# A change to a kernel

A Trainium2 kernel in raw Bass. Each change is traced through the code before it is run; then its result is given, and at the end why.

## The inputs

From the reference program:

~~~python
kernel_name = 'mk_flamingo_gated_d2_seqx_r4_3dc5e5'
~~~

The reference program's inputs, by name, type and shape:

~~~text
x: float32 [8, 256, 512]
ctx_2048: float32 [8, 256, 512]
_lenS2: int32 [8]
g_xattn: float32 [2]
g_ffn: float32 [2]
L0_ffn_gate_w: float32 [512, 32]
L0_ffn_w_gate: float32 [32, 512, 192]
L0_ffn_w_up: float32 [32, 512, 192]
L0_ffn_w_down: float32 [32, 192, 512]
L1_xattn_w_q: float32 [512, 512]
L1_xattn_b_q: float32 [512]
L1_xattn_w_k: float32 [512, 512]
L1_xattn_b_k: float32 [512]
L1_xattn_w_v: float32 [512, 512]
L1_xattn_b_v: float32 [512]
L1_xattn_w_k_img: float32 [512, 512]
L1_xattn_b_k_img: float32 [512]
L1_xattn_w_v_img: float32 [512, 512]
L1_xattn_b_v_img: float32 [512]
L1_xattn_w_o: float32 [512, 512]
L1_xattn_b_o: float32 [512]
L1_xattn_g_q: float32 [512]
L1_xattn_g_k: float32 [512]
L1_xattn_g_k_img: float32 [512]
L1_ffn_weight: float32 [512, 512]
L1_ffn_bias: float32 [512]
~~~

## The kernel

This version passes the check below. Parts that the changes do not touch are left out, as marked.

~~~python
import numpy as np
from contextlib import ExitStack
import concourse.bass as bass
from concourse import mybir
F32 = mybir.dt.float32
F16 = mybir.dt.float16
BF16 = mybir.dt.bfloat16
I32 = mybir.dt.int32
ALU = mybir.AluOpType
ACT = mybir.ActivationFunctionType
AX = mybir.AxisListType.X
P = 128
B, S, H = 8, 256, 512
T = B * S
QT = S // P
HC = H // P
NH, D = 16, 32
E, FI, TOPK = 32, 192, 8
CAP = 2 * (T * TOPK // E)
TPE = CAP // P
BPE = T // P
NONE = E * BPE
MT = T * TOPK // P + E
ROW = H + E
GU = 2 * FI
WEXP = HC * GU + 2 * H
NR, NW, NY = 2, 4, 4
AHEAD = 4
SENT = 6
LAST_ADDS = 4
BY_ACT = (1, 3, 5)
CLEAR = 8
LN_EPS, RMS_EPS, TERN_EPS = 1e-5, 1e-6, 1e-10
MASKED = -1e30
SC_N = 2.0**10
SC_C = 2.0**8
SC_W = 2.0**8
SC_Q, SC_K = 2.0**4, 2.0**11
SC_H = 2.0**6
SC_A = 2.0**8
ROUND = 1.5 * 2.0**23
ORDER = (2, 3, 0, 1)
STEPS = QT * NH // 2
class Chain:
    def __init__(self, eng, sem, per_batch):
        self.eng, self.sem, self.per = eng, sem, per_batch
        self.base, self.n = 0, 0
    def batch(self, b):
        self.base, self.n = b * self.per, 0
    def mark(self, ins):
        ins.then_inc(self.sem, 1)
        self.n += 1
    def settle(self):
        self.eng.wait_ge(self.sem, self.base + self.n)
    def link(self, ins):
        self.mark(ins)
        self.settle()
    def end(self, name):
        assert self.n == self.per, (name, self.n, self.per)
def broadcast_rows(ap, n):
    return bass.AP(ap.tensor, ap.offset, [[0, n], [1, ap.shape[-1]]])
def rep(ap, n, at):
    dims = [list(d) for d in ap.ap]
    dims.insert(at, [0, n])
    return bass.AP(ap.tensor, ap.offset, dims)
def keep_warm(nc, bank, id16, n):
    for _ in range(n):
        nc.tensor.matmul(bank[:, :], id16[:], rep(id16[:], 4, 1), start=True, stop=True)
class Batch:
    def __init__(self, n, par, half):
        self.n, self.par, self.half = n, par, half
    def next(self):
        return Batch(self.n + 1, 1 - self.par, self.half + self.par)
    def prev(self):
        return Batch(self.n - 1, 1 - self.par, self.half - (1 - self.par))
def over_batches(first, body, last):
    first(Batch(0, 0, 0))
    for n in range(1, B - 1):
        body(Batch(n, n % 2, n // 2))
    last(Batch(B - 1, 1, (B - 1) // 2))
ORDER_PREP0 = ["ln", "c", "S0", "S1", "xn", "S2", "S3", "q", "S4", "S5", "S6", "S7"]
ORDER_POST0 = ["o0", "m0", "o1", "m1", "pw", "n0", "x0", "n1", "x1", "y0", "y1", "z0", "z1", "g", "ra", "rb", "ex"]
ORDER_POST0 += ["rc", "pos", "rd", "re", "rf", "rg"]
# ... lines 84 to 105 left out
        9: ["<P4", "<S2"], 10: ["S3", "P5"], 12: ["S4", "S5"], 13: ["S6", "S7"], 15: ["v"]},
    act={0: ["sc"], 1: ["T0"], 2: ["T1"], 4: ["sx"], 5: ["P0"], 6: ["P1", "T2"], 7: ["k0", "T3"], 8: ["k1", "P3"],
         9: ["P4"], 10: ["k2"], 11: ["k3"]},
    pool={5: ["xc"], 7: ["P1"], 11: ["P4"]},
    dve={0: ["sc"], 2: ["P0"], 4: ["xc", "P1", "xn"], 6: ["sx", "P2"], 7: ["k0", "P3"], 8: ["k1", "S0", "S1"],
         9: ["P4", "S2"], 10: ["S3", "r", "k2"], 11: ["P5"], 12: ["k3", "S4", "S5"], 13: ["S6", "S7"]})
POST1 = dict(
    pe={0: ["a0"], 1: ["a1"], 5: ["<c0", "c1"], 6: ["d0"], 8: ["d1"], 13: ["<g0", "g1"], 14: ["<h0"], 15: ["h1"]},
    act={1: ["b0"], 4: ["b1", "c0"], 5: ["c1"], 11: ["f0"], 13: ["f1", "g0", "g1"]},
    pool={10: ["d1"]},
    dve={0: ["a0"], 1: ["a1"], 3: ["b0"], 5: ["b1"], 7: ["d0"], 9: ["d1"], 11: ["e"], 12: ["f0"], 13: ["f1"],
         14: ["h0"], 15: ["h1"]})
POST_LAST1 = dict(
    pe={0: ["a0"], 1: ["a1"], 3: ["<c0", "c1"], 4: ["d0"], 5: ["d1"], 8: ["<g0", "g1"], 9: ["<h0", "h1"]},
    act={1: ["b0"], 2: ["b1"], 3: ["c0", "c1"], 7: ["f0", "f1"], 8: ["g0", "g1"]},
    pool={5: ["d1"]},
    dve={0: ["a0"], 1: ["a1"], 2: ["b0", "b1"], 4: ["d0"], 5: ["d1"], 6: ["e"], 7: ["f0", "f1"], 9: ["h0"], 10: ["h1"]})
FIRST_HALF = dict(
    pe={9: ["a0"], 12: ["<c0"], 13: ["<d0"]},
    act={11: ["b0"], 12: ["c0"]},
    pool={14: ["d0"]},
    dve={10: ["a0"], 11: ["b0"], 14: ["d0"]})
SECOND_HALF = dict(pe=["a1", "g0", "c1", "h0", "d1", "g1", "h1"], act=["f0", "b1", "g0", "c1", "f1", "g1"], pool=["d1"],
                   dve=["e0", "a1", "f0", "b1", "h0", "d1", "e1", "f1", "h1"])
IDLE_IN, IDLE_BEHIND = {4: 5}, {3: 5, 4: 2, 9: 5, 10: 2}
TABLES = dict(PREP0=PREP0, POST0=POST0, PREP1=PREP1, POST1=POST1)
def pieces(table, s):
    return [piece.lstrip("<") for piece in table.get(s, [])]
def in_order(table, order):
    found = [piece for s in table for piece in pieces(table, s)]
    return [piece for piece in order if piece in found]
def side_work(prep, post, do_prep, do_post):
    def side(s, early):
        todo = [(do_prep, piece) for piece in prep.get(s, [])]
        todo[1:1] = [(do_post, piece) for piece in post.get(s, [])]
        for do, piece in todo:
            if piece.startswith("<") == early:
                do(piece.lstrip("<"))
    return side
class Attention:
    def __init__(self, nc, sb, sem, bank, tag, causal, scale, v, id32, id16, idb, maskb):
        self.nc, self.causal, self.scale, self.v = nc, causal, scale, v
        self.id32, self.id16, self.idb, self.maskb = id32, id16, idb, maskb
        self.pS, self.pT, self.pO = bank[0:2], (bank[2:4] if causal else (bank[2],)), bank[4]
        self.banks = (bank[5], bank[7 if causal else 3])
        self.parts = sb(tag + "parts", [P, 2 * QT, NH, 4, D], F16)
        self.stack = sb(tag + "stack", [P, 2, 2, NH, S], F16)
        self.nmax = sb(tag + "nmax", [P, 4, 2])
        self.bias = sb(tag + "bias", [P, 4, 2])
        self.probs = sb(tag + "probs", [P, 2, 2, S])
        self.probsT = sb(tag + "probsT", [P, 2, 4 * P])
        self.sums = sb(tag + "sums", [P, 2, QT, NH])
        self.outT = sb(tag + "outT", [P, 2, QT, H])
        self.hi_ready, self.parts_ready = sem(tag + "hi_ready"), sem(tag + "parts_ready")
        self.stack_ps, self.stack_ready, self.stack_by_act = sem(tag + "stack_ps"), sem(tag + "stack_ready"), sem(tag + "stack_by_act")
        self.scores_made, self.max_made, self.bias_made = sem(tag + "scores"), sem(tag + "max"), sem(tag + "bias_s")
        self.probs_made, self.turned, self.probsT_made = sem(tag + "probs_s"), sem(tag + "turned"), sem(tag + "probsT_s")
        self.out_made, self.out_read = sem(tag + "out_made"), sem(tag + "out_read")
    def copied(self, n, k):
        if not self.causal:
            return self.stack_ready, 8 * n + k + 2
        if k in BY_ACT:
            return self.stack_by_act, len(BY_ACT) * n + BY_ACT.index(k) + 1
        rest = [i for i in range(8) if i not in BY_ACT]
        return self.stack_ready, len(rest) * n + rest.index(k) + 2
    def wait_stack(self, eng, n):
        eng.wait_ge(*self.copied(n, 5))
        eng.wait_ge(*self.copied(n, 7))
    def nk_of(self, s):
        return P if self.causal and s < STEPS // 2 else S
    def pe_scores(self, b, s):
        qt, nk = s // (STEPS // 2), self.nk_of(s)
        for u in range(2):
            h = 2 * (s % (STEPS // 2)) + u
            o = self.pS[s % 2][:, u * S : u * S + nk]
            last = self.nc.tensor.matmul(o, self.stack[:, b.par, 0, h, qt * P : (qt + 1) * P],
                                    self.stack[:, b.par, 1, h, 0:nk], start=True, stop=not self.causal)
            if self.causal:
                last = self.nc.tensor.matmul(self.pS[s % 2][:, u * S + qt * P : u * S + (qt + 1) * P], self.idb[:], self.maskb[:],
                                        start=False, stop=True)
        last.then_inc(self.scores_made, 1)
    def pe_pv(self, pe, b, s):
        qt, j = s // (STEPS // 2), s % (STEPS // 2)
        nkt = self.nk_of(s) // P
        pe.wait_ge(self.probsT_made, STEPS * b.n + s + 1)
        if j == 0:
            pe.wait_ge(self.out_read, 2 * b.n + qt + 1)
        for u in range(2):
            h = 2 * j + u
            r, g = h % 4, h // 4
            for kt in range(nkt):
                last = self.nc.tensor.matmul(self.pO[D * r : D * r + D, g * P : (g + 1) * P], self.v[:, b.par, kt, D * h : D * h + D],
                                        self.probsT[:, s % 2, (2 * kt + u) * P : (2 * kt + u + 1) * P],
                                        start=kt == 0, stop=kt == nkt - 1)
        if j == STEPS // 2 - 1:
            last.then_inc(self.out_made, 1)
    def pe_step(self, pe, b, s, more, before=True, between=None):
        nkt = self.nk_of(s) // P
        pe.wait_ge(self.probs_made, STEPS * b.n + s + 1)
        if s + 2 < STEPS:
            self.pe_scores(b, s + 2)
        elif more:
            if s + 2 == STEPS:
                self.wait_stack(pe, b.next().n)
            self.pe_scores(b.next(), s + 2 - STEPS)
        if len(self.pT) == 1 and not (isinstance(b.n, int) and b.n == 0 and s == 0):
            pe.wait_ge(self.probsT_made, STEPS * b.n + s)
        for kt in range(nkt):
            for u in range(2):
                last = self.nc.tensor.transpose(self.pT[s % len(self.pT)][:, (2 * kt + u) * P : (2 * kt + u + 1) * P],
                                           self.probs[:, s % 2, u, kt * P : (kt + 1) * P], self.id32[:])
        last.then_inc(self.turned, 1)
        if between:
            between()
        if s > 0:
            self.pe_pv(pe, b, s - 1)
        elif before:
            self.pe_pv(pe, b.prev(), STEPS - 1)
    def act_exp(self, act, b, s):
        qt, nk = s // (STEPS // 2), self.nk_of(s)
        act.wait_ge(self.bias_made, STEPS * b.n + s + 1)
        for u in range(2):
            h = 2 * (s % (STEPS // 2)) + u
            last = self.nc.scalar.activation(self.probs[:, s % 2, u, 0:nk], self.pS[s % 2][:, u * S : u * S + nk], ACT.Exp,
                                        bias=self.bias[:, s % 4, u : u + 1], scale=self.scale,
                                        accum_out=self.sums[:, b.par, qt, h : h + 1])
        last.then_inc(self.probs_made, 1)
    def act_step(self, act, b, s, more):
        if s + 1 < STEPS:
            self.act_exp(act, b, s + 1)
        elif more:
            self.act_exp(act, b.next(), 0)
        w = self.nk_of(s) // P * 2 * P
        act.wait_ge(self.turned, STEPS * b.n + s + 1)
        self.nc.scalar.activation(self.probsT[:, s % 2, 0:w], self.pT[s % len(self.pT)][:, 0:w], ACT.Copy).then_inc(self.probsT_made, 1)
        if self.causal and s == STEPS // 2:
            self.act_out(act, b, 0)
        if self.causal and s == 0 and b.n > 0:
            self.act_out(act, b.prev(), 1)
    def act_out(self, act, b, t):
        act.wait_ge(self.out_made, 2 * b.n + t + 1)
        self.nc.scalar.activation(self.outT[:, b.par, t, :], self.pO[:, :], ACT.Copy).then_inc(self.out_read, 1)
    def act_stack(self, act, b, k):
        j = ORDER[k // 2]
        act.wait_ge(self.stack_ps, 8 * b.n + k + 9)
        self.nc.scalar.activation(self.stack[:, b.par, j // QT, 8 * (k % 2) : 8 * (k % 2) + 8, (j % QT) * P : (j % QT + 1) * P],
                                  self.banks[k % len(self.banks)][:, :].bitcast(F16).rearrange("p (h q) -> p h q", h=8), ACT.Copy).then_inc(self.stack_by_act, 1)
    def dve_max(self, dve, b, s):
        nk = self.nk_of(s)
        dve.wait_ge(self.scores_made, STEPS * b.n + s + 1)
        v = self.pS[s % 2][:, :].rearrange("p (u k) -> p u k", u=2)[:, :, 0:nk]
        self.nc.vector.tensor_reduce(self.nmax[:, s % 4, :], v, AX, ALU.max).then_inc(self.max_made, 1)
        dve.wait_ge(self.max_made, STEPS * b.n + s + 1)
        self.nc.vector.tensor_scalar(self.bias[:, s % 4, :], self.nmax[:, s % 4, :], -self.scale, None, ALU.mult).then_inc(self.bias_made, 1)
    def dve_step(self, dve, b, s, more, before=True):
        if s + 2 < STEPS:
            self.dve_max(dve, b, s + 2)
        elif more:
            self.dve_max(dve, b.next(), s + 2 - STEPS)
        if s == STEPS // 2 and not self.causal:
            self.dve_out(dve, b, 0)
        if s == 0 and before and not self.causal:
            self.dve_out(dve, b.prev(), 1)
    def dve_out(self, dve, b, t):
        dve.wait_ge(self.out_made, 2 * b.n + t + 1)
        self.nc.vector.tensor_copy(self.outT[:, b.par, t, :], self.pO[:, :]).then_inc(self.out_read, 1)
    def part(self, j, which):
        return self.parts[:, j, :, which * (2 if j < QT else 1), :]
    def act_hi(self, act, b, i, src, scale):
        act.wait_ge(self.stack_ps, 8 * b.n + 2 * i + 2)
        self.nc.scalar.activation(self.part(ORDER[i], 0), src.rearrange("p (h d) -> p h d", d=D), ACT.Copy, scale=scale)\
          .then_inc(self.hi_ready, 1)
    def dve_lo(self, dve, b, i, src, scale, chain):
        j = ORDER[i]
        dve.wait_ge(self.hi_ready, 4 * b.n + i + 1)
        chain.link(self.nc.vector.scalar_tensor_tensor(self.part(j, 1), src.rearrange("p (h d) -> p h d", d=D), scale,
                                                       self.part(j, 0), ALU.mult, ALU.subtract))
        if j < QT:
            dup, of = self.parts[:, j, :, 1:4:2, :], self.parts[:, j, :, 0:4:2, :]
        else:
            dup, of = self.parts[:, j, :, 2:4, :], self.parts[:, j, :, 0:2, :]
        self.nc.vector.tensor_copy(dup, of).then_inc(self.parts_ready, 1)
    def pe_stack(self, pe, b, k):
        j = ORDER[k // 2]
        pe.wait_ge(self.parts_ready, 4 * b.n + k // 2 + 1)
        n, before = b.n - (k < 2), (k - 2) % 8
        if n >= 0:
            pe.wait_ge(*self.copied(n, before))
        o = self.banks[k % len(self.banks)][:, :].bitcast(F16)
        for u in range(8):
            last = self.nc.tensor.transpose(o[:, u * P : (u + 1) * P],
                                            self.parts[:, j, 8 * (k % 2) + u, :, :].rearrange("p a d -> p (a d)"), self.id16[:])
        last.then_inc(self.stack_ps, 1)
    def dve_stack(self, dve, b, k):
        j = ORDER[k // 2]
        dve.wait_ge(self.stack_ps, 8 * b.n + k + 9)
        self.nc.vector.tensor_copy(self.stack[:, b.par, j // QT, 8 * (k % 2) : 8 * (k % 2) + 8, (j % QT) * P : (j % QT + 1) * P],
                                   self.banks[k % len(self.banks)][:, :].bitcast(F16).rearrange("p (h q) -> p h q", h=8)).then_inc(self.stack_ready, 1)
class Shared:
    def __init__(self, nc, es):
        def sb(name, shape, dt=F32):
            return es.enter_context(nc.sbuf_tensor(name, shape, dt))
        def dram(name, shape, dt=F32):
            return nc.dram_tensor(name, shape, dt, kind="Internal").ap()
# ... lines 310 to 326 left out
        self.bank = [es.enter_context(nc.psum_tensor(f"bank{i}", [P, 512], F32)) for i in range(8)]
# ... lines 328 to 334 left out
        self.vecs_in, self.ctx_in = es.enter_context(nc.semaphore("vecs_in")), es.enter_context(nc.semaphore("ctx_in"))
        self.y_added = [es.enter_context(nc.semaphore(f"y_added{t}")) for t in range(QT)]
        self.y_out = [es.enter_context(nc.semaphore(f"y_out{i}")) for i in range(NY)]
        self.odd_added = [es.enter_context(nc.semaphore(f"odd_added{t}")) for t in range(QT)]
    def gather(self, nc, to, n, t, k, add):
        ix = bass.IndirectOffsetOnAxis(ap=self.slot_ix[:, QT * n + t, k : k + 1], axis=0)
        if add:
            return nc.gpsimd.indirect_dma_start(to, None, self.y_tiles[0 : (MT + 1 - k) * P, :], ix, compute_op=ALU.add)
        return nc.gpsimd.indirect_dma_start(to, None, self.y_tiles[0 : (MT + 1 - k) * P, :], ix)
# ... lines 344 to 356 left out
    def add_rows(self, nc, pool, n, i):
        turn, t = divmod(i, QT)
        done = TOPK * n + turn - TOPK // 2
        pool.wait_ge(self.y_added[t], 16 * done)
        self.gather(nc, self.xs[:, QT * n + t, :], n, t, TOPK - 1 - turn, True).then_inc(self.y_added[t], 16)
class Plan:
    def __init__(self, nc, es):
        def sb(name, shape, dt=F32):
            return es.enter_context(nc.sbuf_tensor(name, shape, dt))
        def sem(name):
            return es.enter_context(nc.semaphore(name))
# ... lines 368 to 391 left out
    def send_last(self, nc, shared, i):
        k, t = TOPK - 1 - i // QT, i % QT
        nc.gpsimd.indirect_dma_start(shared.x_slots, bass.IndirectOffsetOnAxis(ap=shared.slot_ix[:, QT * (B - 1) + t, k : k + 1], axis=0),
                                     shared.xe[:, (B - 1) % 2, t, :], None,
                                     bounds_check=NONE * P - 1, oob_is_err=False).then_inc(self.last_sent[k], 16)
    def clear(self, sp, shared, e):
        row = sp.value_load(self.t_free[0:1, e : e + 1], min_val=0, max_val=NONE * P)
        sp.dma_start(shared.x_slots[bass.ds(row, P), :], shared.blank[:, :]).then_inc(self.cleared[e // 4], 16)
def layer0(nc, shared, plan, proj, x, ctx, g_xattn, g_ffn, gate_w, w_experts, mats, ternary):
    es = ExitStack()
    with es:
        def sb(name, shape, dt=F32):
            return es.enter_context(nc.sbuf_tensor(name, shape, dt))
        def sem(name):
            return es.enter_context(nc.semaphore(name))
        def sems(name, n):
            return [sem(f"{name}{i}") for i in range(n)]
# ... lines 409 to 455 left out
        N_CONST, FIRST_SEND = 21, 10
        stage = at.parts[:, :, :, :, :].rearrange("p j h a d -> p (j h a d)").bitcast(F32)[:, 0 : HC * H]
        bX, bGU, bHT = bank[0:2], bank[2:4], bank[4:6]
        TAB_FREE, TAB_X, TAB_DVE, TAB_MOVE = 1, 19, 29, 33
        PREP, POST = TABLES["PREP0"], TABLES["POST0"]
        READ, COPIED = ["o0", "o1", "g", "pos"], ["x0", "x1"]
        M_POST = 6
        def pe_prep0(pe, b, piece):
            at.pe_stack(pe, b, int(piece[1]))
        def act_prep0(act, b, piece):
            if piece == "q":
                for t in range(QT):
                    act.wait_ge(xn_ready, QT * b.n + t + 1)
                    at.act_hi(act, b, QT + t, xn[:, t, :], SC_N)
            if piece[0] == "S":
                at.act_stack(act, b, int(piece[1]))
            if piece == "c":
                act.wait_ge(c_loaded[b.par], 16 * b.half + 16)
                for t in range(QT):
                    at.act_hi(act, b, t, cbuf[:, b.par, t, :], SC_C)
        def pool_prep0(pool, b, piece):
            if piece == "ln":
                pool.wait_ge(x_var, b.n + 1)
                nc.gpsimd.tensor_tensor(rstd[:, 0, :], mv[:, 0, :, 1], neghalf[:, 0:QT], ALU.pow).then_inc(x_rstd, 1)
# ... lines 480 to 537 left out
        def part_of(b, t, k):
            return xe[:, b.par, t, 0:H].bitcast(F16)[:, k * H : (k + 1) * H]
        def act_post0(act, b, piece):
# ... lines 541 to 543 left out
            elif piece[0] == "y":
                t = int(piece[1])
                act.wait_ge(xe_norm, QT * b.n + t + 1)
                if t == 0 and b.n >= 2:
                    act.wait_ge(xe_sent[b.par], 16 * QT * TOPK * b.half)
                nc.scalar.activation(part_of(b, t, 0), xen[:, t, :], ACT.Copy, scale=SC_N).then_inc(xe_hi, 1)
            else:
                t = int(piece[1])
                act.wait_ge(post_ps, M_POST * b.n + 3 + t)
                nc.scalar.activation(xeT[:, t, :], mPost[:, :], ACT.Copy).then_inc(post_copied, 1)
        def pool_post0(pool, b, piece):
            pool.wait_ge(p_var, b.n + 1)
            nc.gpsimd.tensor_tensor(rstd[:, 1, :], mv[:, 1, :, 1], neghalf[:, 0:QT], ALU.pow).then_inc(p_rstd, 1)
        def pool_send(pool, b, k):
            if k == 0:
                pool.wait_ge(xe_lo, QT * b.n + QT)
                pool.wait_ge(xe_full, b.n + 1)
                pool.wait_ge(slots_ready, b.n + 1)
                pool.sem_inc(pool_post, 1)
            t = k // TOPK
            nc.gpsimd.indirect_dma_start(shared.x_slots, bass.IndirectOffsetOnAxis(ap=slot_ix[:, QT * b.n + t, k % TOPK : k % TOPK + 1], axis=0),
                                         xe[:, b.par, t, :], None,
                                         bounds_check=NONE * P - 1, oob_is_err=False).then_inc(xe_sent[b.par], 16)
        K_POST0 = 22
        def dve_post0(dve, b, piece, chain):
            def mine(t):
                return xs[:, bass.ds(QT * b.n + t, 1), :].rearrange("p a h -> p (a h)") if not isinstance(b.n, int) else xs[:, QT * b.n + t, :]
            t = int(piece[1]) if piece[1:].isdigit() else 0
            if piece[0] == "o":
# ... lines 573 to 595 left out
            elif piece == "ra":
# ... lines 597 to 600 left out
                for t in range(QT):
                    chain.mark(nc.vector.max(top[:, t, :], lg[:, t, :]))
            elif piece == "rb":
                chain.settle()
# ... lines 605 to 617 left out
            elif piece == "rd":
                dve.wait_ge(gate_exp, b.n + 1)
                chain.link(nc.vector.tensor_tensor(ex[:, :, :], ex[:, :, :], chosen[:, :, :], ALU.mult))
                chain.link(nc.vector.tensor_reduce(ws[:, :], ex[:, :, :], AX, ALU.add))
                chain.link(nc.vector.tensor_scalar(ws[:, :], ws[:, :], SC_H * SC_W, None, ALU.mult))
                chain.mark(nc.vector.reciprocal(ws[:, :], ws[:, :]))
# ... lines 624 to 633 left out
            elif piece == "rg":
                chain.settle()
                dve.sem_inc(dve_held, 1)
                for t in range(QT):
                    chain.mark(nc.vector.max(k8[:, t, :], key[:, t, :]))
                chain.settle()
                nc.vector.tensor_scalar(slot_ix[:, QT * b.n : QT * b.n + QT, :], k8[:, :, :], -1.0, None, ALU.add).then_inc(slots_ready, 1)
                chain.end("post0")
        @block.sync
        def _(sp):
# ... lines 644 to 648 left out
            def load(b):
                bi = b.n if isinstance(b.n, int) else bass.ds(b.n, 1)
                src = (lambda v: v[b.n]) if isinstance(b.n, int) else (lambda v: v[bass.ds(b.n, 1)].rearrange("a p t h -> p (a t) h"))
                sp.dma_start(xs[:, bass.ds(QT * b.n, QT), :], src(xv)).then_inc(x_loaded[b.par], 16)
                sp.dma_start(cbuf[:, b.par, :, :], src(cv)).then_inc(c_loaded[b.par], 16)
            def body(b):
                sp.wait_ge(at.out_made, 2 * b.prev().n + 2)
                load(b.next())
# ... lines 657 to 661 left out
            def weights_of(b):
                if b.n in (2, 3):
                    sp.dma_start(plan.raw[:, b.n - 2, :], w_experts[b.n - 2]).then_inc(plan.first_in[b.n - 2], 16)
# ... lines 665 to 675 left out
            def const(ins):
                ins.then_inc(consts, 1)
                n[0] += 1
                pool.wait_ge(consts, n[0])
            def select(m, op, fill, base, step, mult):
                const(g.affine_select(out=m, in_=m, compare_op=op, fill=fill, base=base, pattern=[[step, m.shape[-1]]],
                                      channel_multiplier=mult))
# ... lines 683 to 706 left out
            def send_next():
                n, k = divmod(sends[0], SENDS)
                pool_send(pool, Batch(n, n % 2, n // 2), k)
                sends[0] += 1
            def body(b, prep, post):
                for s in range(STEPS):
                    for piece in pieces(POST["pool"], s) if post else []:
                        pool_post0(pool, b.prev(), piece)
                    for piece in pieces(PREP["pool"], s) if prep else []:
                        pool_prep0(pool, b.next(), piece)
                    ready = SENDS * (b.n - 1 + (s >= FIRST_SEND))
                    if sends[0] < ready:
                        pool.wait_ge(at.probs_made, STEPS * b.n + s + 1)
                        send_next()
# ... lines 721 to 744 left out
        def _(act):
# ... lines 746 to 752 left out
            def body(b, prep, post, more):
                for s in range(STEPS):
                    at.act_step(act, b, s, more)
                    for piece in pieces(POST["act"], s) if post else []:
                        act_post0(act, b.prev(), piece)
                    for piece in pieces(PREP["act"], s) if prep else []:
                        act_prep0(act, b.next(), piece)
# ... lines 760 to 765 left out
            for c in range(HC):
                nc.scalar.activation(proj.ternary[:, c * H : (c + 1) * H], stage[:, c * H : (c + 1) * H], ACT.Abs,
                                     accum_out=plan.absum[:, c : c + 1]).then_inc(plan.abs_made, 1)
        def tables(dve):
            v, chain = nc.vector, Chain(dve, plan.tab, 0)
            dve.wait_ge(plan.tab_ps, 1)
            row_e, row_f, row_w, row_n, row_a, row_b, row_c = plan.rows
            row_u, row_x = row_c, row_f
            chain.mark(v.scalar_tensor_tensor(plan.t_free[:, :], bHT[1][0:1, 0:E], float(CAP), shared.first_free[:, :], ALU.min, ALU.add))
            chain.link(v.tensor_copy(plan.counts[:, :], bX[0][0:E, 0:1]))
            chain.link(v.tensor_scalar(plan.over[:, :], shared.thr[:, :], plan.counts[:, 0:1], None, ALU.is_lt))
            chain.link(v.tensor_reduce(plan.tiles[:, :], plan.over[:, :], AX, ALU.add))
            chain.mark(v.tensor_scalar(plan.tiles16[:, :], plan.tiles[:, :], 1.0, None, ALU.add))
            assert chain.n == 5
# ... lines 780 to 819 left out
        def _(dve):
# ... lines 821 to 833 left out
            def body(b, do_prep, do_post, more):
                for s in range(STEPS):
                    at.dve_step(dve, b, s, more, before=do_post)
                    for piece in pieces(POST["dve"], s) if do_post else []:
                        dve_post0(dve, b.prev(), piece, post)
                    for piece in pieces(PREP["dve"], s) if do_prep else []:
                        dve_prep0(dve, b.next(), piece, prep)
# ... lines 841 to 843 left out
            def ternary_scale():
                v, c, sc = nc.vector, Chain(dve, plan.tern, 0), proj.scale
                dve.wait_ge(plan.abs_ps, 1)
                c.link(v.tensor_reduce(sc[:, 0:1], bank[7][:, 0:HC], AX, ALU.add))
                c.link(v.tensor_scalar(sc[:, 0:1], sc[:, 0:1], 1.0 / (H * H), None, ALU.mult))
                c.mark(v.tensor_scalar(sc[:, 3:4], sc[:, 0:1], 1.0 / SC_N, None, ALU.mult))
                c.link(v.tensor_scalar(sc[:, 1:2], sc[:, 0:1], TERN_EPS, None, ALU.add))
                c.link(v.reciprocal(sc[:, 2:3], sc[:, 1:2]))
# ... lines 852 to 866 left out
            def body(b, prep, post, more):
                side = side_work(PREP["pe"] if prep else {}, POST["pe"] if post else {},
                                 lambda piece: pe_prep0(pe, b.next(), piece), lambda piece: pe_post0(pe, b.prev(), piece))
                for s in range(STEPS):
                    at.pe_step(pe, b, s, more, before=post, between=lambda: side(s, True))
                    idle = at.pT[(s + 1) % 2]
                    keep_warm(nc, idle, id16, IDLE_IN.get(s, 0) if post else 0)
                    side(s, False)
                    keep_warm(nc, idle, id16, IDLE_BEHIND.get(s, 0) if post else 0)
# ... lines 876 to 899 left out
class Projections:
    def __init__(self, nc, es):
        def sb(name, shape, dt=F32):
            return es.enter_context(nc.sbuf_tensor(name, shape, dt))
        self.w_hi = sb("w_hi", [P, 4, HC * H], F16)
        self.w_lo = sb("w_lo", [P, 4, HC * H], F16)
        self.ternary = sb("ternary", [P, HC * H], F16)
        self.scale = sb("scale", [P, 4])
class Tile:
    def __init__(self, n, place, oct):
        self.n, self.place, self.oct = n, place, oct
    def at(self, d):
        q, place = divmod(self.place + d, 8)
        return Tile(self.n + d, place, self.oct + q)
    def exists(self):
        return not isinstance(self.n, int) or 0 <= self.n < MT
    def column(self):
        return slice(self.n, self.n + 1) if isinstance(self.n, int) else bass.ds(self.n, 1)
def over_tiles(eng, step, turn=8, first=5, last=3):
    for t in range(first):
        step(Tile(t, t % 8, t // 8))
    with eng.Fori(0, (MT - last - first) // turn) as i:
        for k in range(turn):
            q, place = divmod(first + k, 8)
            step(Tile(turn * i + first + k, place, i + q))
    for t in range(MT - last, MT):
        step(Tile(t, t % 8, t // 8))
def experts(nc, shared, plan, proj, w_experts, mats, ternary, ctx, vecs):
    es = ExitStack()
    with es:
        def sb(name, shape, dt=F32):
            return es.enter_context(nc.sbuf_tensor(name, shape, dt))
        def sem(name):
            return es.enter_context(nc.semaphore(name))
        def sems(name, n):
            return [sem(f"{name}{i}") for i in range(n)]
# ... lines 936 to 958 left out
        def _(sp):
            x_blocks = shared.x_slots.rearrange("(n p) h -> n p h", p=P)
            y_blocks = shared.y_tiles[P : (MT + 1) * P, :].rearrange("(n p) h -> n p h", p=P)
            def load(t):
                block = sp.value_load(t_x[0:1, t.column()], min_val=0, max_val=NONE)
                sp.dma_start(xg[:, t.place, :], x_blocks[bass.ds(block, 1)].rearrange("a p h -> p (a h)")).then_inc(x_in[t.place], 16)
            def store(t):
                sp.wait_ge(y_ready, t.n + 1)
                sp.dma_start(y_blocks[bass.ds(t.n, 1)].rearrange("a p h -> p (a h)"), ysb[:, t.place % NY, :]).then_inc(y_out[t.place % NY], 16)
            def first_rows(t):
                sp.wait_ge(plan.last_sent[TOPK - 1 - t], 16 * QT)
# ... lines 970 to 975 left out
            def step(t):
                if t.at(-4).exists():
                    store(t.at(-4))
                if t.at(AHEAD).exists():
                    if isinstance(t.n, int) and t.n + AHEAD < E and (t.n + AHEAD) % 4 == 0:
                        sp.wait_ge(cleared[(t.n + AHEAD) // 4], 64)
                    if isinstance(t.n, int) and t.n + AHEAD < TOPK:
                        first_rows(t.n + AHEAD)
                    load(t.at(AHEAD))
                if isinstance(t.n, int) and t.n + CLEAR < E:
                    plan.clear(sp, shared, t.n + CLEAR)
                if isinstance(t.n, int) and 0 <= t.n - (E - 8) < 7:
                    k = t.n - (E - 8)
                    sp.dma_start(shared.vec[:, k, :], broadcast_rows(vecs[k], P)).then_inc(shared.vecs_in, 16)
                if isinstance(t.n, int) and t.n == E:
                    sp.dma_start(shared.cbuf1[:, :, :], ctx.rearrange("b (t p) h -> b p t h", p=P)[0]).then_inc(shared.ctx_in, 16)
            over_tiles(sp, step, first=E + AHEAD, last=AHEAD)
# ... lines 993 to 995 left out
        def _(pool):
            def load(e):
                if e >= NR:
                    pool.wait_ge(weights_ready, e - NR + 1)
                pool.dma_start(raw[:, e % NR, :], w_experts[e]).then_inc(w_in[e % NR], 16)
            def landed(e):
                if e < NR:
                    pool.wait_ge(plan.first_in[e], 16)
                else:
                    pool.wait_ge(w_in[e % NR], 16 * (e // NR))
                pool.sem_inc(raw_ready, 1)
            def load_matrix(m):
                if m < 4:
                    pool.dma_start(stage[:, :], mats[m].rearrange("p c h -> p (c h)")).then_inc(stage_in, 16)
                else:
                    pool.dma_start(stage[:, :].rearrange("p (c h) -> p c h", c=HC), ternary.rearrange("(c p) h -> p c h", p=P)).then_inc(stage_in, 16)
# ... lines 1012 to 1020 left out
            def step_of(ins):
                ins.then_inc(moving, 1)
                steps[0] += 1
                pool.wait_ge(moving, steps[0])
            def move(e):
                step_of(nc.gpsimd.tensor_scalar(slot_f[:, 1, :], slots, float((e + 1) * BPE * P), moved[:, e : e + 1], ALU.is_ge, ALU.mult))
                step_of(nc.gpsimd.tensor_tensor(slot_f[:, 0, :], slot_f[:, 0, :], slot_f[:, 1, :], ALU.add))
            def keep():
                f, g, mask = (slot_f[:, i, :] for i in range(3))
                step_of(nc.gpsimd.tensor_copy(f, slots))
                step_of(nc.gpsimd.tensor_scalar(g, f, 0.5 - CAP, 1.0 / (BPE * P), ALU.add, ALU.mult))
                step_of(nc.gpsimd.tensor_scalar(mask, g, ROUND, None, ALU.add))
                step_of(nc.gpsimd.tensor_scalar(mask, mask, -ROUND, None, ALU.add))
                step_of(nc.gpsimd.tensor_tensor(g, g, mask, ALU.subtract))
                step_of(nc.gpsimd.tensor_scalar(mask, g, 0.0, 1.0, ALU.is_lt, ALU.mult))
            def place():
                step_of(nc.gpsimd.tensor_scalar(slot_f[:, 0, :], slot_f[:, 0, :], float(P), None, ALU.add))
                step_of(nc.gpsimd.tensor_tensor(slot_f[:, 0, :], slot_f[:, 0, :], slot_f[:, 2, :], ALU.mult))
                step_of(nc.gpsimd.tensor_copy(slots, slot_f[:, 0, :]))
            def part(i):
# ... lines 1041 to 1048 left out
                else:
                    step_of(nc.gpsimd.tensor_scalar(q, q, proj.scale[:, 2:3], ROUND, ALU.mult, ALU.add))
                    step_of(nc.gpsimd.tensor_scalar(q, q, -ROUND, 1.0, ALU.add, ALU.min))
                    step_of(nc.gpsimd.tensor_scalar(proj.ternary[:, at], q, -1.0, None, ALU.max))
                if c == HC - 1 and m < 4:
                    load_matrix(m + 1)
            keep()
# ... lines 1056 to 1070 left out
        def _(pe):
            id32, id16 = shared.id32, shared.id16
            pe.sem_inc(y_ps, 1)
            def turn(t):
                pe.wait_ge(x_in[t.place], 16 * t.oct + 16)
                if t.at(-2).exists():
                    pe.wait_ge(x_ready, t.n - 1)
                rows, o = xg[:, t.place, 0:H].bitcast(F16), bX[t.place % 2][:, :].bitcast(F16)
                for c in range(2 * HC):
                    last = nc.tensor.transpose(o[:, c * P : (c + 1) * P], rows[:, c * P : (c + 1) * P], id16[:])
                last.then_inc(x_ps, 1)
            def gate_up(t, e):
# ... lines 1083 to 1088 left out
                for c in range(HC):
                    for k, (xo, wp) in enumerate(passes):
                        last = nc.tensor.matmul(bGU[t.place % 2][:, 0:GU], xT[:, t.place % 2, xo + c * P : xo + (c + 1) * P],
                                                wp[:, bass.ds(w, 1), c * GU : (c + 1) * GU].rearrange("p a w -> p (a w)"),
                                                start=c == 0 and k == 0, stop=c == HC - 1 and k == 2)
                last.then_inc(gu_ps, 1)
            def turn_h(t):
                pe.wait_ge(h_ready, t.n + 1)
                if t.at(-2).exists():
                    pe.wait_ge(ht_ready, t.n - 1)
                o = bHT[t.place % 2][:, :].bitcast(F16)
                for c in range(3):
                    last = nc.tensor.transpose(o[:, c * P : (c + 1) * P], hp[:, t.place % 2, c * P : (c + 1) * P], id16[:])
                last.then_inc(ht_ps, 1)
# ... lines 1103 to 1116 left out
            def step(t):
                code = pe.value_load(t_pe[0:1, t.column()])
                e, before = code & (E - 1), code >> 5
                if t.at(1).exists():
                    turn(t.at(1))
                gate_up(t, e)
                if t.at(-2).exists():
                    turn_h(t.at(-2))
                if t.at(-3).exists():
                    down(t.at(-3), before)
# ... lines 1127 to 1135 left out
        def _(act):
            def copy_x(t):
                act.wait_ge(x_ps, t.n + 1)
                if t.at(-2).exists():
                    act.wait_ge(gu_ps, t.n - 1)
                nc.scalar.activation(xT[:, t.place % 2, :], bX[t.place % 2][:, :].bitcast(F16), ACT.Copy).then_inc(x_ready, 1)
            def silu_of(t):
                act.wait_ge(gu_ps, t.n + 1)
                if t.at(-2).exists():
                    act.wait_ge(h_made, t.n - 1)
                nc.scalar.activation(sg[:, t.place % 2, :], bGU[t.place % 2][:, 0:FI], ACT.Silu, scale=1.0 / (SC_N * SC_W))\
                  .then_inc(silu, 1)
            def copy_h(t):
                act.wait_ge(ht_ps, t.n + 1)
                if t.at(-2).exists():
                    act.wait_ge(y_ps, t.n)
                nc.scalar.activation(hT[:, t.place % 2, :], bHT[t.place % 2][:, :].bitcast(F16)[:, 0 : 3 * P], ACT.Copy)\
                  .then_inc(ht_ready, 1)
            def weigh(t):
                e = act.value_load(t_e[0:1, t.column()]) & (E - 1)
                act.wait_ge(y_ps, t.n + 2)
                if t.at(-NY).exists():
                    act.wait_ge(y_out[t.place % NY], 16 * (2 * t.oct + t.place // NY))
                nc.scalar.activation(ysb[:, t.place % NY, :], bY[t.place % 2][:, :], ACT.Copy,
                                     scale=xg[:, t.place, bass.ds(e + H, 1)]).then_inc(y_ready, 1)
            nc.scalar.preload_act_table(ACT.Silu)
            copy_x(Tile(0, 0, 0))
            def step(t):
                if t.at(1).exists():
                    copy_x(t.at(1))
                silu_of(t)
                if t.at(-2).exists():
                    copy_h(t.at(-2))
                if t.at(-3).exists():
                    weigh(t.at(-3))
# ... lines 1171 to 1178 left out
        def _(dve):
            v = nc.vector
            def hidden(t):
                dve.wait_ge(silu, t.n + 1)
                if t.exists() and t.at(-1).exists():
                    dve.wait_ge(h_ready, t.n)
                v.scalar_tensor_tensor(hv[:, :], bGU[t.place % 2][:, FI:GU], SC_H / (SC_N * SC_W), sg[:, t.place % 2, :],
# ... lines 1186 to 1195 left out
            LATE = 3 * WEXP // 10
            def split(e, freed, early, late):
                w = e & (NW - 1)
                pick = lambda m, a, b: m[:, bass.ds(e & (NR - 1) if m is raw else w, 1), a:b].rearrange("p a w -> p (a w)")
                if early:
                    if freed is not None:
                        dve.wait_ge(y_ps, freed + 1)
                    dve.wait_ge(raw_ready, e + 1)
# ... lines 1204 to 1216 left out
            def step(t):
                code = dve.value_load(t_dve[0:1, t.column()])
                with dve.If((code & 1) > 0):
                    split((code >> 2) & (E - 1), None, False, True)
                hidden(t)
                with dve.If((code & 2) > 0):
                    split((code >> 7) & (E - 1), (code >> 12) & 255, True, False)
            over_tiles(dve, step, turn=4)
def layer1(nc, shared, weights, ctx, out):
    es = ExitStack()
    with es:
        def sb(name, shape, dt=F32):
            return es.enter_context(nc.sbuf_tensor(name, shape, dt))
        def sem(name):
            return es.enter_context(nc.semaphore(name))
# ... lines 1232 to 1236 left out
        B_O, B_T, G_Q, G_K = 3, 4, 5, 6
# ... lines 1238 to 1268 left out
        PREP, POST = TABLES["PREP1"], TABLES["POST1"]
        def post_of(b):
            return POST_LAST1 if b.n == B - 1 else POST
        K_Q_V = [(0, 0, 2), (0, 1, 3), (1, 2, 0), (1, 3, 1), (2, 0, 0), (2, 1, 1)]
        K_V_Q = [(0, 0, 2), (0, 1, 3), (2, 0, 0), (1, 2, 0), (1, 3, 1), (2, 1, 1)]
        def products_of(b):
            return K_Q_V if b.n == 0 else K_V_Q
        def squared_of(b):
            return [k for k, (m, _, _) in enumerate(products_of(b)) if m < 2]
        BOTH = ["a0", "a1", "c0", "c1", "d0", "d1", "g0", "g1", "h0", "h1"]
        HALVES = ["a0", "c0", "d0", "a1", "g0", "c1", "h0", "d1", "g1", "h1"]
        COPIES, SPLITS = "cg", "bf"
        def uses_of(b):
            return HALVES if b.n == B - 1 else BOTH
        def copied_of(b):
            return [u for u in uses_of(b) if u[0] in COPIES]
        def read_of(b):
            return [u for u in uses_of(b) if u[0] not in COPIES]
        def bank_of(b, t):
            return bProj if b.n == B - 1 and t == 0 else bPost
        def nth_split(b, piece):
            t, second = int(piece[1]), SPLITS.index(piece[0])
            return 4 * b.n + (2 * t + second if b.n == B - 1 else t + 2 * second) + 1
        def mine(b, t):
            if isinstance(b.n, int):
                return xs[:, QT * b.n + t, :]
            return xs[:, bass.ds(QT * b.n + t, 1), :].rearrange("p a h -> p (a h)")
        def products(o, xT, m):
            passes = [(0, w_hi[:, m, :]), (0, w_lo[:, m, :]), (H, w_hi[:, m, :])] if m < 4 else \
                     [(0, weights.ternary[:, :]), (H, weights.ternary[:, :])]
            todo = [(c, xo, w) for c in range(HC) for xo, w in passes]
            for n, (c, xo, w) in enumerate(todo):
                last = nc.tensor.matmul(o, xT[:, xo + c * P : xo + (c + 1) * P], w[:, c * H : (c + 1) * H],
                                        start=n == 0, stop=n == len(todo) - 1)
            return last
        def turn16(o, src):
            for k in range(2 * HC):
                last = nc.tensor.transpose(o[:, :].bitcast(F16)[:, k * P : (k + 1) * P], src[:, k // HC, (k % HC) * P : (k % HC + 1) * P],
                                           shared.id16[:])
            return last
        def pe_prep(pe, b, piece):
# ... lines 1310 to 1317 left out
            elif piece[0] == "P":
                m, j, _ = products_of(b)[k]
                pe.wait_ge(t_read, 4 * b.n + j + 1)
                if not (isinstance(b.n, int) and 6 * b.n + k == 0):
                    pe.wait_ge(pj_read, 6 * b.n + k)
                products(bProj[:, :], halfT[:, j, :], m).then_inc(pj_ps, 1)
# ... lines 1324 to 1329 left out
        def source(k):
            return cbuf[:, k, :] if k < QT else xn[:, k - QT, :]
        def act_prep(act, b, piece):
            k = int(piece[1]) if piece[1:].isdigit() else 0
            if piece == "sx":
                act.wait_ge(xn_ready, b.n + 1)
                for t in range(QT, 2 * QT):
                    nc.scalar.activation(halves[:, t, 0, :], source(t), ACT.Copy, scale=SC_N).then_inc(half_hi, 1)
            elif piece == "sc":
                act.wait_ge(at.stack_ps, 8 * b.n + 8)
                act.wait_ge(ctx_in, 16 * b.n + 16)
                for t in range(QT):
                    nc.scalar.activation(halves[:, t, 0, :], source(t), ACT.Copy, scale=SC_C).then_inc(half_hi, 1)
            elif piece[0] == "T":
                act.wait_ge(t_ps, 4 * b.n + k + 1)
                if k == 0 and not (isinstance(b.n, int) and b.n == 0):
                    act.wait_ge(pj_ps, 6 * b.n)
                nc.scalar.activation(halfT[:, k, :], at.banks[k % 2][:, :].bitcast(F16), ACT.Copy).then_inc(t_read, 1)
            elif piece[0] == "P":
                j, n = products_of(b)[k][2], 4 * b.n + squared_of(b).index(k)
                act.wait_ge(pj_read, 6 * b.n + k + 1)
                if not (isinstance(n, int) and n == 0):
                    act.wait_ge(sq_made, n)
                nc.scalar.activation(junk[:, :], proj[:, j, :], ACT.Square, accum_out=ss[:, j : j + 1]).then_inc(sq_made, 1)
            elif piece[0] == "k":
                j = ORDER[k]
# ... lines 1356 to 1362 left out
        ROWS = QT * TOPK
# ... lines 1364 to 1377 left out
        K_PREP = 2 * QT + 2 * QT
        def dve_prep_(dve, b, piece, chain):
# ... lines 1380 to 1396 left out
            elif piece in ("sx", "sc"):
                if piece == "sc" and b.n > 0:
                    chain.batch(b.n)
                for j in range(QT) if piece == "sc" else range(QT, 2 * QT):
# ... lines 1401 to 1422 left out
        def pe_post(pe, b, piece):
# ... lines 1424 to 1430 left out
            else:
                before = uses[k - 1] if k else "h1"
            if k == 0 and bank is bProj:
                pe.wait_ge(pj_read, 6 * B)
            elif before[0] in COPIES:
# ... lines 1436 to 1449 left out
        def act_post(act, b, piece):
            t = int(piece[1]) if piece[1:] else 0
            if piece[0] in "bf":
                act.wait_ge(a_ready, nth_split(b, piece))
                nc.scalar.activation(a16[:, t, 0, :], att[:, t, :], ACT.Copy, scale=SC_A if piece[0] == "b" else SC_N).then_inc(a_hi, 1)
            elif piece[0] in COPIES:
                act.wait_ge(po_ps, 10 * b.n + uses_of(b).index(piece) + 1)
                nc.scalar.activation(aT[:, t, :], bank_of(b, t)[:, :].bitcast(F16), ACT.Copy).then_inc(po_copied, 1)
        def pool_post(pool, b, piece):
            t = int(piece[1])
            which = slice(t, t + 1) if b.n == B - 1 else slice(0, QT)
            pool.wait_ge(p_var, b.n + 1 + (t if b.n == B - 1 else 0))
            nc.gpsimd.tensor_tensor(rstd[:, 1, which], mv[:, 1, which, 1], shared.neghalf[:, which], ALU.pow).then_inc(p_rstd, 1)
        K_POST = 1 + 3 * QT
        def dve_post_(dve, b, piece, chain):
# ... lines 1465 to 1467 left out
            if piece[0] == "a":
                if t == 0:
                    chain.batch(b.n)
                if last or t == 0:
                    which = slice(t, t + 1) if last else slice(0, QT)
                    dve.wait_ge(at.probs_made, STEPS * b.n + (STEPS // QT * (t + 1) if last else STEPS))
# ... lines 1474 to 1501 left out
            elif piece[0] == "h":
                dve.wait_ge(po_ps, 10 * b.n + uses.index(piece) + 1)
                dve.wait_ge(out_free, 2 * b.n + 1)
                v.scalar_tensor_tensor(outb[:, t, :], bank_of(b, t)[:, :], weights.scale[:, 3:4], vec[:, B_T, :], ALU.mult, ALU.add).then_inc(po_read, 1)
                dve.wait_ge(po_read, 6 * b.n + read_of(b).index(piece) + 2)
                v.scalar_tensor_tensor(outb[:, t, :], outb[:, t, :], gates[:, 3:4], mine(b, t), ALU.mult, ALU.add).then_inc(out_ready, 1)
                if t == QT - 1 and not last:
                    chain.end("post1")
        @block.sync
        def _(sp):
            cv = ctx.rearrange("b (t p) h -> b p t h", p=P)
            ov = out.rearrange("b (t p) h -> b p t h", p=P)
            at_batch = lambda v, b: v[b.n] if isinstance(b.n, int) else v[bass.ds(b.n, 1)].rearrange("a p t h -> p (a t) h")
            def load(b):
                sp.dma_start(cbuf[:, :, :], at_batch(cv, b)).then_inc(ctx_in, 16)
            def store(b):
                sp.wait_ge(out_ready, 2 * b.n + 2)
                sp.dma_start(at_batch(ov, b), outb[:, :, :]).then_inc(out_stored, 16)
                sp.wait_ge(out_stored, 16 * b.n + 16)
                sp.sem_inc(out_free, 2)
            def load_next(b):
                sp.wait_ge(at.parts_ready, 4 * b.n + 4)
                load(b.next())
# ... lines 1525 to 1550 left out
            def add_next(n):
                for _ in range(n):
                    shared.add_rows(nc, pool, *divmod(added[0], ROWS))
                    added[0] += 1
# ... lines 1555 to 1559 left out
            def body(b, prep, post):
                for s in range(STEPS):
                    for piece in pieces(post_of(b)["pool"], s) if post else []:
                        pool_post(pool, b.prev(), piece)
                    for piece in pieces(FIRST_HALF["pool"], s) if b.n == B - 1 else []:
                        pool_post(pool, b, piece)
                    for piece in pieces(PREP["pool"], s) if prep else []:
                        pool_prep(pool, b.next(), piece)
                    if b.n + 2 < B:
                        pool.wait_ge(at.probs_made, STEPS * b.n + s + 1)
                        add_next(1)
# ... lines 1571 to 1580 left out
            def body(b, prep, post, more):
                for s in range(STEPS):
                    at.act_step(act, b, s, more)
                    for piece in pieces(post_of(b)["act"], s) if post else []:
                        act_post(act, b.prev(), piece)
                    for piece in pieces(FIRST_HALF["act"], s) if b.n == B - 1 else []:
                        act_post(act, b, piece)
                    for piece in pieces(PREP["act"], s) if prep else []:
                        act_prep(act, b.next(), piece)
# ... lines 1590 to 1617 left out
            def body(b, do_prep, do_post, more):
                for s in range(STEPS):
                    at.dve_step(dve, b, s, more, before=do_post)
                    for piece in pieces(post_of(b)["dve"], s) if do_post else []:
                        dve_post_(dve, b.prev(), piece, post)
                    for piece in pieces(FIRST_HALF["dve"], s) if b.n == B - 1 else []:
                        dve_post_(dve, b, piece, post)
                    for piece in pieces(PREP["dve"], s) if do_prep else []:
                        dve_prep_(dve, b.next(), piece, prep)
# ... lines 1627 to 1646 left out
            def body(b, prep, post, more):
                side = side_work(PREP["pe"] if prep else {}, post_of(b)["pe"] if post else {},
                                 lambda piece: pe_prep(pe, b.next(), piece), lambda piece: pe_post(pe, b.prev(), piece))
                for s in range(STEPS):
                    at.pe_step(pe, b, s, more, before=post, between=lambda: side(s, True))
                    side(s, False)
                    for piece in pieces(FIRST_HALF["pe"], s) if b.n == B - 1 else []:
                        pe_post(pe, b, piece)
# ... lines 1655 to 1662 left out
def flamingo(nc, x, ctx, g_xattn, g_ffn, gate_w, w_experts, mats, vecs, ternary, out):
    with ExitStack() as es:
        shared = Shared(nc, es)
        weights = Projections(nc, es)
        with ExitStack() as es_plan:
            plan = Plan(nc, es_plan)
            layer0(nc, shared, plan, weights, x, ctx, g_xattn, g_ffn, gate_w, w_experts, mats, ternary)
            experts(nc, shared, plan, weights, w_experts, mats, ternary, ctx, vecs)
        layer1(nc, shared, weights, ctx, out)
# ... lines 1672 to 1686 left out
def kernel(**inputs):
# ... lines 1688 to 1693 left out
    for name, a in arrange(inputs).items():
        arrays[f"in_{name}_dram"] = _np.ascontiguousarray(a)
        args.append(nc.dram_tensor(f"in_{name}_dram", a.shape, _mybir.dt.from_np(a.dtype), kind="ExternalInput").ap())
    args.append(nc.dram_tensor("out_0_dram", (B, S, H), F32, kind="ExternalOutput").ap())
# ... lines 1698 to 1701 left out
~~~

## The check

Each version is built for the chip and then run in the instruction-level simulator with its race detector on. The run must end, and the outputs must be finite and agree with the reference within bounds. A version can fail by a data race, a semaphore race, a deadlock, NaN or inf, wrong values, a read of memory that it has not written, or a refusal by the build. The simulator fills memory that was never written with NaN and refuses most reads of bytes that still belong to an earlier tile.

## Change 1, to the kernel above

~~~diff
--- before.py
+++ after.py
@@ -33,6 +33,7 @@
 LN_EPS, RMS_EPS, TERN_EPS = 1e-5, 1e-6, 1e-10
 MASKED = -1e30
 SC_N = 2.0**10
+HUGE = 3.0e38
 SC_C = 2.0**8
 SC_W = 2.0**8
 SC_Q, SC_K = 2.0**4, 2.0**11
@@ -150,7 +151,7 @@
         self.banks = (bank[5], bank[7 if causal else 3])
         self.parts = sb(tag + "parts", [P, 2 * QT, NH, 4, D], F16)
         self.stack = sb(tag + "stack", [P, 2, 2, NH, S], F16)
-        self.nmax = sb(tag + "nmax", [P, 4, 2])
+        self.scaled = sb(tag + "scaled", [P, 2, 2, S])
         self.bias = sb(tag + "bias", [P, 4, 2])
         self.probs = sb(tag + "probs", [P, 2, 2, S])
         self.probsT = sb(tag + "probsT", [P, 2, 4 * P])
@@ -158,7 +159,7 @@
         self.outT = sb(tag + "outT", [P, 2, QT, H])
         self.hi_ready, self.parts_ready = sem(tag + "hi_ready"), sem(tag + "parts_ready")
         self.stack_ps, self.stack_ready, self.stack_by_act = sem(tag + "stack_ps"), sem(tag + "stack_ready"), sem(tag + "stack_by_act")
-        self.scores_made, self.max_made, self.bias_made = sem(tag + "scores"), sem(tag + "max"), sem(tag + "bias_s")
+        self.scores_made, self.bias_made = sem(tag + "scores"), sem(tag + "bias_s")
         self.probs_made, self.turned, self.probsT_made = sem(tag + "probs_s"), sem(tag + "turned"), sem(tag + "probsT_s")
         self.out_made, self.out_read = sem(tag + "out_made"), sem(tag + "out_read")
     def copied(self, n, k):
@@ -253,10 +254,12 @@
     def dve_max(self, dve, b, s):
         nk = self.nk_of(s)
         dve.wait_ge(self.scores_made, STEPS * b.n + s + 1)
-        v = self.pS[s % 2][:, :].rearrange("p (u k) -> p u k", u=2)[:, :, 0:nk]
-        self.nc.vector.tensor_reduce(self.nmax[:, s % 4, :], v, AX, ALU.max).then_inc(self.max_made, 1)
-        dve.wait_ge(self.max_made, STEPS * b.n + s + 1)
-        self.nc.vector.tensor_scalar(self.bias[:, s % 4, :], self.nmax[:, s % 4, :], -self.scale, None, ALU.mult).then_inc(self.bias_made, 1)
+        if s >= 2 or not (isinstance(b.n, int) and b.n == 0):
+            dve.wait_ge(self.bias_made, STEPS * b.n + s - 1)
+        for u in range(2):
+            last = self.nc.vector.tensor_scalar(self.scaled[:, s % 2, u, 0:nk], self.pS[s % 2][:, u * S : u * S + nk], -self.scale, HUGE,
+                                                ALU.mult, ALU.min, accum_out=self.bias[:, s % 4, u : u + 1])
+        last.then_inc(self.bias_made, 1)
     def dve_step(self, dve, b, s, more, before=True):
         if s + 2 < STEPS:
             self.dve_max(dve, b, s + 2)
~~~

### Trace

1. The diff, hunk by hunk.
 - Hunk 1 adds the constant `HUGE = 3.0e38`.
 - Hunk 2 replaces SBUF tile `nmax` [P, 4, 2] by `scaled` [P, 2, 2, S], float32, in each `Attention`.
 - Hunk 3 drops the semaphore `max_made`; `scores_made` and `bias_made` stay.
 - Hunk 4 rewrites `dve_max`. The `tensor_reduce`, the `max_made` wait and the one-operand `tensor_scalar` go. In come a conditional wait on `bias_made` and two `tensor_scalar` instructions that read `pS[s % 2]`, write `scaled[:, s % 2, u, 0:nk]` and put their accumulator in `bias[:, s % 4, u : u + 1]`. The second carries the increment of `bias_made`.

2. Space and names. `scaled` takes 2·2·256·4 = 4096 bytes per partition and `nmax` gave 4·2·4 = 32 back, so growth is 4064 bytes per instance. The layers' full allocations are partly left out, so no total can be formed. In the printed lines `nmax` and `max_made` occur only where the diff removes them. One semaphore fewer is created per instance.

3. Shapes. STEPS = 2·16//2 = 16. In the causal instance `nk_of(s)` is 128 for s = 0..7 and 256 after; otherwise it is 256. For u = 1 and nk = 128 the input is columns 256..383 of the bank, the half that `pe_scores` writes with `u * S : u * S + nk`, and the output is `scaled[:, s % 2, 1, 0:128]`, also 128 wide. For nk = 256 both sides are 256 wide. The two column reads together equal the old `rearrange` view. Nothing reads `scaled`, so its unwritten halves are harmless.

4. Is each operand legal? The instruction has one PSUM input, a float32 SBUF output and a [P, 1] float32 accumulator output in SBUF. The Trainium skill's PSUM page lets VectorE read PSUM and limits it to one PSUM tensor input. There is no second SBUF tensor input, so the quadrant hang has no A instruction here. The Trainium skill names `tensor_scalar` with an accumulator output as an existing form.

5. What value does the accumulator hold? The first operation gives -scale·score; a minimum with 3.0e38 leaves any finite score of this kernel alone. Folded by minimum along the free dimension, this gives min(-scale·score) = -scale·max(score) for a positive scale. The old pair computed -scale·max(score); rounding a product is monotonic, so the same bits follow. The masked entries are about -1e30, and times -scale they are large positive numbers that the minimum ignores. If `HUGE` were used as a seed, or applied to the fold's result, the minimum would still be unchanged. The Trainium skill does not say that the second operation is the fold; an additive fold would give a huge bias on masked rows. The choice of `ALU.min` with a neutral `HUGE` is consistent only with the fold by the second operation, and that stays the one assumption.

6. The wait counts. Batch 0, s = 0 and s = 1: the condition is false and no wait is issued; both halves of `scaled` are fresh. Batch 0, s = 2: waits `bias_made` >= 1, met by s = 0. Batch 0, s = 15: waits >= 14, met by s = 13. Batch 1, s = 0: waits >= 15, met by batch 0's s = 14, which wrote `scaled[:, 0]`. Batch 1, s = 1: waits >= 16, met by s = 15. Batch 7, s = 15: waits >= 7·16+14 = 126, met by its s = 13. `over_batches` gives plain integers. Each wait is on an increment earlier on the same queue, so it cannot block for ever, and VectorE is the only incrementer, one per step.

7. Overwrites of `scaled`. Step s rewrites what step s-2 wrote. The wait covers the u = 1 instruction of s-2. Does it cover u = 0, which carries no increment? The Trainium skill calls the VectorE queue strict FIFO, and a held instruction or the per-instruction DRAIN keeps the next from starting before the pipe empties, so u = 0 is finished when u = 1 completes. The pair u = 0 and u = 1 of one step touch disjoint columns of `scaled` and of `bias`.

8. `bias` reuse. Step s writes slot s % 4, last written at s-4; the wait for s-2's increment covers that. ScalarE read that slot in `act_exp` of s-4. VectorE waits `scores_made` for s; PE issued those scores after `probs_made` for s-2, which ScalarE raises after `act_exp` of s-2, past s-4. Ordered.

9. Bank conflicts. ScalarE reads `pS[s % 2]` after `bias_made` >= 16n+s+1, which rises only with the second `tensor_scalar`; by then the first one's read is over. PE rewrites the bank for s+2 after `pe.wait_ge(self.probs_made, STEPS * b.n + s + 1)`, downstream of that. Step s of VectorE waits for `scores_made` before its first PSUM read. No pair is left on one bank.

10. The accumulator result reaching ScalarE: the skill describes an accumulating op as two instructions, main and accumulator read. `last.then_inc` is on the builder's instruction, and `act_exp` uses the same form with `accum_out=self.sums`, whose reader waits `probs_made`. The producer's increment on completion includes its output.

11. The removed `max_made` wait also acted as a drain of VectorE at every step. Does another piece need it? `dve_lo` links through its chain before copying `dup`; its next rewrite is behind `hi_ready`, which goes through `stack_ps` and `parts_ready`. `h` waits on `po_read` between its two instructions. `rd` and `rg` link or settle. `dve_out` follows `dve_max` in `dve_step`, so the removed wait never covered its write of `outT` for the piece that comes next. Much of `dve_prep0`, `dve_post0` and `dve_post_` is left out, so nothing is concluded on those lines.

12. Weighing. No printed line shows a race, a blocked wait or a missing writer. The riskiest new access is the rewrite of `scaled[:, s % 2]`, closed by `dve.wait_ge(self.bias_made, STEPS * b.n + s - 1)`. What remains open is the minimum fold of the accumulator, a hidden reliance on the old drain, and 4 KiB of space. The forecast is that the version passes.

Verdict before the run: it passes the check (chance of passing: 77 in 100).

### Result

The version passed the check. It also gave the right result on a Trainium2 chip.

## Why change 1 passed

A near version failed with a data race:

~~~text
RaceCondition: Single-core race (core 0)
WRITE(l0_scaled) without proper synchronization with prior op WRITE(l0_scaled) which is DVE instruction #22, but this WRITE is only synchronized with DVE instructions through #21.
[cut]
~~~

From that version to this one:

~~~diff
--- before.py
+++ after.py
@@ -152,5 +152,5 @@
         self.parts = sb(tag + "parts", [P, 2 * QT, NH, 4, D], F16)
         self.stack = sb(tag + "stack", [P, 2, 2, NH, S], F16)
-        self.scaled = sb(tag + "scaled", [P, 2, S])
+        self.scaled = sb(tag + "scaled", [P, 2, 2, S])
         self.bias = sb(tag + "bias", [P, 4, 2])
         self.probs = sb(tag + "probs", [P, 2, 2, S])
@@ -255,6 +255,8 @@
         nk = self.nk_of(s)
         dve.wait_ge(self.scores_made, STEPS * b.n + s + 1)
+        if s >= 2 or not (isinstance(b.n, int) and b.n == 0):
+            dve.wait_ge(self.bias_made, STEPS * b.n + s - 1)
         for u in range(2):
-            last = self.nc.vector.tensor_scalar(self.scaled[:, u, 0:nk], self.pS[s % 2][:, u * S : u * S + nk], -self.scale, HUGE,
+            last = self.nc.vector.tensor_scalar(self.scaled[:, s % 2, u, 0:nk], self.pS[s % 2][:, u * S : u * S + nk], -self.scale, HUGE,
                                                 ALU.mult, ALU.min, accum_out=self.bias[:, s % 4, u : u + 1])
         last.then_inc(self.bias_made, 1)
~~~

The weak place is the scratch tile `scaled`, which nothing reads but which VectorE rewrites at every step. The run's message decides the rule: queue order on VectorE does not by itself synchronize two overlapping writes. The Trainium skill's VectorE page agrees that the DRAIN is no data-visibility fence.

In the near version the tile was `[P, 2, S]` and every step wrote `scaled[:, u, 0:nk]`, so step s overwrote step s-1. The wait on `scores_made` reaches back only to step s-2: `pe_step` issues those scores after `probs_made`, and `act_exp` raises that after `bias_made` of s-2. The message says WRITE(l0_scaled) was synchronized only through #21 while the prior write is #22; which steps these are is not printed, but the two writes of one step are disjoint and the write of s-2 is ordered, which leaves the write of step s-1.

The passing version indexes `s % 2`, so the overlapping write is two steps old, and `dve.wait_ge(self.bias_made, STEPS * b.n + s - 1)` names it. At s = 2 it needs 1, raised by s = 0; at batch 1, s = 0 it needs 15, raised by s = 14. The half-tile index removes the adjacent overlap. The scores chain seems to order s-2 already, so whether the explicit wait is also needed is not run.

The trace in hindsight. Step 7 decided it: `scaled` alternates by `s % 2`, so step s meets the write of s-2, which the wait of step 6 covers.

Step 7 is false in "the per-instruction DRAIN keeps the next from starting before the pipe empties": the Trainium skill's VectorE page says a next op that is not held starts earlier. Strict FIFO and the increment on the second instruction carry that step.

The counts 4064, 1, 14, 15, 16 and 126 recount correctly. The result settles the minimum fold of step 5, the space left open in step 2, and the removed `max_made` wait as far as these runs go. Steps 2 and 11 rested partly on left-out lines; step 5 on an assumption about the fold.

To carry over. When a VectorE reduction is replaced by an instruction that also writes a throwaway tile, check that tile for write-after-write across successive steps: find which earlier step the waits really reach, and compare it with the step that last wrote the same slot.
